# Rebalancing small per-batch work across GPSIMD, ScalarE and VectorE: layernorm spread, q/k evacuation and the gate-weight copy

A Trainium2 kernel in raw Bass, reviewed for correctness before it was run.

## The reference

~~~python
import numpy as np
import jax
import jax.numpy as jnp
def _softmax(x, axis=-1):
    return jax.nn.softmax(x, axis=axis)
def _gelu(x):
    return jax.nn.gelu(x, approximate=True)
def _silu(x):
    return jax.nn.silu(x)
def _sigmoid(x):
    return jax.nn.sigmoid(x)
def _layernorm(x, axis=-1, eps=1e-05):
    m = jnp.mean(x, axis=axis, keepdims=True)
    v = jnp.var(x, axis=axis, keepdims=True)
    return (x - m) / jnp.sqrt(v + eps)
def _scatter_add(tgt, idx, src, axis=0):
    return tgt.at[idx].add(src)
def _segment_sum(src, seg, n):
    return jax.ops.segment_sum(src, seg, n)
kernel_name = 'mk_seq_preln_d1_jaxref_r8_ad2240'
def setup_inputs(seed: int=0):
    np.random.seed(seed)
    _w = jnp.asarray
    def _L0_attn_setup():
        import jax, jax.numpy as jnp
        import numpy as np
        B, S, D, H, R = (2, 256, 128, 16, 64)
        HD = D // H
        VOCAB = 2 * R + 1
        key = jax.random.key(seed)
        ks = jax.random.split(key, 7)
        s = 0.02
        return {'x': jax.random.normal(ks[0], (B, S, D), jnp.float32), 'W_qkv': jax.random.normal(ks[1], (D, 3 * D), jnp.float32) * s, 'b_qkv': jnp.zeros((3 * D,), jnp.float32), 'W_out': jax.random.normal(ks[2], (D, D), jnp.float32) * s, 'b_out': jnp.zeros((D,), jnp.float32), 'rel_emb_k': jax.random.normal(ks[3], (VOCAB, HD), jnp.float32) * s, 'rel_emb_v': jax.random.normal(ks[4], (VOCAB, HD), jnp.float32) * s}
    _L0_attn_in = _L0_attn_setup()
    def _L0_ffn_setup():
        import jax, jax.numpy as jnp
        import numpy as np
        NUM_EXPERTS = 8
        TOP_K = 2
        key = jax.random.key(seed)
        ks = jax.random.split(key, 5)
        B, L, E, H, N = (2, 256, 128, 256, NUM_EXPERTS)
        return {'x': jax.random.normal(ks[0], (B, L, E), dtype=jnp.float32), 'gate_kernel': jax.random.normal(ks[1], (E, N), dtype=jnp.float32) / np.sqrt(E), 'w0_kernel': jax.random.normal(ks[2], (N, E, H), dtype=jnp.float32) / np.sqrt(E), 'w1_kernel': jax.random.normal(ks[3], (N, E, H), dtype=jnp.float32) / np.sqrt(E), 'wo_kernel': jax.random.normal(ks[4], (N, H, E), dtype=jnp.float32) / np.sqrt(H)}
    _L0_ffn_in = _L0_ffn_setup()
    _d = {'L0_attn_x': _L0_attn_in['x'], 'L0_attn_W_qkv': _L0_attn_in['W_qkv'], 'L0_attn_b_qkv': _L0_attn_in['b_qkv'], 'L0_attn_W_out': _L0_attn_in['W_out'], 'L0_attn_b_out': _L0_attn_in['b_out'], 'L0_attn_rel_emb_k': _L0_attn_in['rel_emb_k'], 'L0_attn_rel_emb_v': _L0_attn_in['rel_emb_v'], 'L0_ffn_gate_kernel': _L0_ffn_in['gate_kernel'], 'L0_ffn_w0_kernel': _L0_ffn_in['w0_kernel'], 'L0_ffn_w1_kernel': _L0_ffn_in['w1_kernel'], 'L0_ffn_wo_kernel': _L0_ffn_in['wo_kernel']}
    _x0 = _d['L0_attn_x']
    _d['L0_attn_x'] = jax.random.normal(jax.random.fold_in(jax.random.key(seed), 1), (32, 256, 128), dtype=_x0.dtype)
    del _x0
    return _d
def reference(L0_attn_x, L0_attn_W_qkv, L0_attn_b_qkv, L0_attn_W_out, L0_attn_b_out, L0_attn_rel_emb_k, L0_attn_rel_emb_v, L0_ffn_gate_kernel, L0_ffn_w0_kernel, L0_ffn_w1_kernel, L0_ffn_wo_kernel):
    def _L0_attn_ref(x, W_qkv, b_qkv, W_out, b_out, rel_emb_k, rel_emb_v):
        import jax, jax.numpy as jnp
        import numpy as np
        B, S, D, H, R = (2, 256, 128, 16, 64)
        HD = D // H
        VOCAB = 2 * R + 1
        b, s, d = x.shape
        hd = d // H
        idx = jnp.arange(s)
        dist = jnp.clip(idx[None, :] - idx[:, None], -R, R) + R
        pe_k = rel_emb_k[dist]
        pe_v = rel_emb_v[dist]
        qkv = (x @ W_qkv + b_qkv).reshape(b, s, 3, H, hd)
        qkv = jnp.transpose(qkv, (2, 0, 3, 1, 4))
        q, k, v = (qkv[0], qkv[1], qkv[2])
        q = q / jnp.sqrt(jnp.asarray(hd, x.dtype))
        score = jnp.einsum('bhqd,bhkd->bhqk', q, k) + jnp.einsum('bhqd,qkd->bhqk', q, pe_k)
        attn = jax.nn.softmax(score, axis=-1)
        ctx = jnp.einsum('bhqk,bhkd->bhqd', attn, v) + jnp.einsum('bhqk,qkd->bhqd', attn, pe_v)
        ctx = jnp.transpose(ctx, (0, 2, 1, 3)).reshape(b, s, d)
        return ctx @ W_out + b_out
    def _L0_ffn_ref(x, gate_kernel, w0_kernel, w1_kernel, wo_kernel):
        import jax, jax.numpy as jnp
        import numpy as np
        NUM_EXPERTS = 8
        TOP_K = 2
        B, L, E = x.shape
        gate_logits = jnp.einsum('ble,en->bln', x, gate_kernel)
        top_k_weights, top_k_indices = jax.lax.top_k(gate_logits, TOP_K)
        softmax_probs = jax.nn.softmax(top_k_weights.astype(jnp.float32), axis=-1)
        weights = jnp.zeros_like(gate_logits)
        b_idx = jnp.arange(B)[:, None, None]
        l_idx = jnp.arange(L)[:, None]
        weights = weights.at[b_idx, l_idx, top_k_indices].set(softmax_probs)
        layer_w0 = jnp.einsum('ble,neh->blnh', x, w0_kernel)
        layer_w1 = jnp.einsum('ble,neh->blnh', x, w1_kernel)
        layer_mult = jax.nn.silu(layer_w0) * layer_w1
        intermediate = jnp.einsum('blnh,nhe->blne', layer_mult, wo_kernel)
        output = jnp.einsum('blne,bln->ble', intermediate, weights)
        return output
    x = L0_attn_x
    x = x + _L0_attn_ref(_layernorm(x, axis=-1), L0_attn_W_qkv, L0_attn_b_qkv, L0_attn_W_out, L0_attn_b_out, L0_attn_rel_emb_k, L0_attn_rel_emb_v)
    x = x + _L0_ffn_ref(_layernorm(x, axis=-1), L0_ffn_gate_kernel, L0_ffn_w0_kernel, L0_ffn_w1_kernel, L0_ffn_wo_kernel)
    return x
_drawn_inputs = setup_inputs
def setup_inputs(seed=0):
    import zlib
    import numpy as np
    out = dict(_drawn_inputs(seed))
    spreads = {'L0_attn_b_qkv': (0.0, 0.1), 'L0_attn_b_out': (0.0, 0.1)}
    factors = {'L0_attn_W_qkv': 4.046, 'L0_attn_rel_emb_k': 32.378, 'L0_attn_rel_emb_v': 4.447}
    for name, (base, spread) in spreads.items():
        noise = np.random.default_rng([zlib.crc32(name.encode()), seed]).standard_normal(out[name].shape)
        drawn = base * np.exp(spread * noise) if base else spread * noise
        out[name] = jnp.asarray(drawn.astype(out[name].dtype))
    for name, factor in factors.items():
        out[name] = (out[name] * factor).astype(out[name].dtype)
    return out
~~~

## The kernel before

This version passed the check below.

Parts that the change does not touch are left out, as marked.

~~~python
from contextlib import ExitStack
import numpy as np
import concourse.bass as bass
from concourse import mybir
from concourse.alu_op_type import AluOpType as ALU
F32 = mybir.dt.float32
F32R = mybir.dt.float32r
U32 = mybir.dt.uint32
ACT = mybir.ActivationFunctionType
AX = mybir.AxisListType
P = 128
NB, S, D = 32, 256, 128
H, HD = 16, 8
R = 64
NC = S // P
UH = 8
HU = 4
NU = NB * H // UH
NE, HID = 8, 256
NM = HID // P
BT = 512
NK = NB * S // BT
WIN = R + P
PITCH = WIN + P
VS = 32
EPS = 1e-5
BIG = 3.0e38
def counted(eng, reg, count):
    if isinstance(count.v, int):
        return count.v
# ... lines 31 to 41 left out
def layer_program(nc, x, w_qkv, w_out, gate, w0, w1, wo, bqk, bv, bout, ek_win, ek_ref, ev_rows, ev_edge,
                  ident_in, sel_in, pick_in, iota_in, mask_in, out):
    ctx = ExitStack()
    with ctx:
        def sb(name, shape, dt=F32):
            return ctx.enter_context(nc.sbuf_tensor(name, shape, dt))
        def bank(name):
            return ctx.enter_context(nc.psum_tensor(name, [P, 512], F32))
        def sem(name):
            return ctx.enter_context(nc.semaphore(name))
# ... lines 52 to 134 left out
        lscr = nc.dram_tensor("lscr", [2, NC, P, HU, PITCH], F32, kind="Internal").ap()
        pscr = nc.dram_tensor("pscr", [2, NC, P, HU, PITCH], F32, kind="Internal").ap()
        x1d = nc.dram_tensor("x1d", [NB * S, D], F32, kind="Internal").ap()
        CST, IST = P * HU * PITCH, HU * PITCH
# ... lines 139 to 187 left out
        LOOP = (4, 15)
        LAST = NK + 2
# ... lines 190 to 198 left out
        def _(sp):
# ... lines 200 to 202 left out
            for dst, src in ((ident[:, :], ident_in), (iota[:, :], iota_in), (mask[:, :], mask_in),
# ... lines 204 to 206 left out
                sp.dma_start(dst, src).then_inc(s_const, 16)
            sp.wait_ge(s_zero, 1)
            zv = sneg[:, 0, :, :].rearrange("p c (h m) -> p (c h) m", h=2)
            for half in range(2):
# ... lines 211 to 217 left out
            def store_l(u, half):
# ... lines 219 to 221 left out
                sp.wait_ge(s_margin, 16 * 8)
                sp.wait_ge(s_l, ready0)
                if u.i >= 1:
                    sp.wait_ge(s_br[half], ready1)
                for c, at in ((0, 0), (1, P)):
                    sp.dma_start(lscr[half, c, :, :, at:at + WIN], lrow[:, half, c, :, :]).then_inc(s_lw[half], 16)
            def load_bias(u, half):
# ... lines 229 to 231 left out
                sp.wait_ge(s_margin, 16 * 8)
                sp.wait_ge(s_lw[half], ready0)
                if u.i >= 1:
                    sp.wait_ge(s_ttr, ready1)
                heads = slice(HU * half, HU * half + HU)
                for c in range(NC):
                    sp.dma_start(bias[:, c, heads, R * c:R * c + WIN], by_key(half, c)).then_inc(s_br[half], 16)
            def store_p(u, half, par):
                ready0 = counted(sp, counts[0], u * 16 + 8 * (half + 1))
                if u.i >= 1:
                    ready1 = counted(sp, counts[1], u * 32)
                sp.wait_ge(s_margin, 16 * 8)
                sp.wait_ge(s_exp, ready0)
                if u.i >= 1:
                    sp.wait_ge(s_pr[half], ready1)
                heads = slice(HU * half, HU * half + HU)
                for c, at in ((0, P - 1), (1, 0)):
                    sp.dma_start(pscr[half, c, :, :, at:at + WIN],
                                 prob[:, par, c, heads, R * c:R * c + WIN]).then_inc(s_pw[half], 16)
            def load_prel(u, half):
# ... lines 252 to 255 left out
                sp.wait_ge(s_margin, 16 * 8)
                sp.wait_ge(s_pw[half], ready0)
                if u.i >= 1:
                    sp.wait_ge(s_rt_ps, ready1)
                    sp.wait_ge(s_tail, ready2)
                heads = slice(HU * half, HU * half + HU)
# ... lines 262 to 266 left out
            def body(t):
                for s in range(4):
                    u = t * 4 + s
                    for n in range(UH):
# ... lines 271 to 310 left out
                        k = t - 3
                        if s in (1, 2) and 0 <= k.i < NK:
                            if s == 1 and n == 1:
                                ready0 = counted(sp, counts[0], k * 32 + 32)
                                if k.i >= 1:
                                    ready1 = counted(sp, counts[1], k * 16)
                                sp.wait_ge(s_margin, 16 * 8)
                                sp.wait_ge(s_x1w, ready0)
                                if k.i >= 1:
                                    sp.wait_ge(s_out, ready1)
                                sp.dma_start(xo[:, :, :], x1_kv[k.v]).then_inc(s_xo, 16)
                            if s == 2 and n == 0:
                                ready = counted(sp, counts[0], k + 1)
                                sp.wait_ge(s_margin, 16 * 8)
                                sp.wait_ge(s_fin, ready)
                                sp.dma_start(out_v[k.v], xo[:, :, :]).then_inc(s_out, 16)
            iterations(sp, body)
            sp.wait_ge(s_x1w, 16 * NB)
            sp.wait_ge(s_out, 16 * NK)
        @block.gpsimd
        def _(gp_):
            counts = [gp_.alloc_register(f"gp__count{i}") for i in range(3)]
            gp_.memset(sneg[:, 0, :, :], 0.0).then_inc(s_zero, 1)
            def spread(b):
                if b.i >= 1:
                    ready0 = counted(gp_, counts[0], b * 2)
                ready1 = counted(gp_, counts[1], b * 2 + 2)
                gp_.wait_ge(s_zero, 1)
                if b.i >= 1:
                    gp_.wait_ge(s_xn, ready0)
                gp_.wait_ge(s_mv, ready1)
                gp_.tensor_scalar(vare[:, :], mv[:, :, 1], EPS, None, ALU.add).then_inc(s_ve, 1)
                gp_.wait_ge(s_ve, (b + 1).v)
                gp_.tensor_tensor(rstd[:, :], vare[:, :], mhalf[:, :], ALU.pow).then_inc(s_rs, 1)
            gp_.memset(mhalf[:, :], -0.5).then_inc(s_mh, 1)
            gp_.wait_ge(s_mh, 1)
            spread(Num(0, 0))
            gp_.wait_ge(s_boot, 1)
            def body(t):
                for s in range(4):
                    for n in range(UH):
                        q = s * UH + n
                        if s % 2 == 0:
                            b = t * 2 + s // 2 + 1
                            if n == 0 and b.i < NB:
                                spread(b)
                            pb = t * 2 + s // 2 - 2
                            if n == 2 and 0 <= pb.i < NB:
                                if pb.i >= 1:
                                    ready0 = counted(gp_, counts[0], pb * 2)
                                ready1 = counted(gp_, counts[1], pb * 2 + 2)
                                gp_.wait_ge(s_zero, 1)
                                if pb.i >= 1:
                                    gp_.wait_ge(s_xn2, ready0)
                                gp_.wait_ge(s_mv2, ready1)
                                gp_.tensor_scalar(vare2[:, :], mv2[:, :, 1], EPS, None, ALU.add).then_inc(s_ve2, 1)
                                gp_.wait_ge(s_ve2, (pb + 1).v)
                                gp_.tensor_tensor(rstd2[:, :], vare2[:, :], mhalf[:, :], ALU.pow).then_inc(s_rs2, 1)
                        else:
                            pb = t * 2 + (s - 3) // 2
                            par = ((s - 3) // 2) % 2
                            if 0 <= pb.i < NB:
                                if n == 2:
                                    gp_.wait_ge(s_tail, (pb * 8 + 8).v)
                                    if pb.i >= 1:
                                        gp_.wait_ge(s_t2, (pb * 2).v)
                                    for c in range(NC):
                                        gp_.tensor_tensor(t1[:, c, :].rearrange("p (h d) -> p h d", d=HD),
                                                          tail[:, par, c, :].unsqueeze(2).to_broadcast([P, H, HD]),
                                                          ev_tail[:, c, :].rearrange("p (h d) -> p h d", d=HD),
                                                          ALU.mult).then_inc(s_t1, 1)
                                if n in (4, 5):
                                    c = n - 4
                                    gp_.wait_ge(s_t3, (pb * 2 + c + 1).v)
                                    gp_.tensor_tensor(cn[:, c, :], t3[:, c, :], edge[:, 1 - c, :],
                                                      ALU.add).then_inc(s_cn, 1)
                                if n == 6:
                                    gp_.wait_ge(s_xr, (pb * 16 + 16).v)
                                    if pb.i == 0:
                                        gp_.wait_ge(s_const2, 16 * 4)
                                    gp_.tensor_tensor(xb[:, :, :], xb[:, :, :],
                                                      bout_sb[:, :].unsqueeze(1).to_broadcast([P, NC, D]),
                                                      ALU.add).then_inc(s_xb, 1)
                        k = t - 1
                        if s == 3 and n == 6 and 0 <= k.i < NK:
                            ready0 = counted(gp_, counts[0], k * 2 + 2)
                            if k.i >= 1:
                                ready1 = counted(gp_, counts[1], k * NE)
                            gp_.wait_ge(s_zero, 1)
                            gp_.wait_ge(s_ws, ready0)
                            if k.i >= 1:
                                gp_.wait_ge(s_wb_ps, ready1)
                            gp_.tensor_copy(ww[:, :], ws[:, :]).then_inc(s_ww, 1)
                        if t.i == 0 and s < 2 and n == 4:
                            w_hi, w_lo = (w[:, s, :, :].rearrange("p n h -> p (n h)") for w in (w01_hi, w01_lo))
                            gp_.wait_ge(s_stage, 16 * (s + 1))
                            gp_.tensor_copy(w_hi, stage).then_inc(s_part, 1)
                            gp_.wait_ge(s_part, 2 * s + 1)
                            gp_.tensor_tensor(w_lo, stage, w_hi.bitcast(F32), ALU.subtract).then_inc(s_part, 1)
                        k = t - 2
                        if 0 <= k.i < NK and q % 2 == 1:
                            kp = k * (NE * NM) + q // 2
                            gp_.wait_ge(s_ag, (kp + 1).v)
                            gp_.wait_ge(s_we, (k * NE + (q // 4 + 1)).v)
                            gp_.tensor_tensor(th, th, we[:, (q // 4) % 2, :], ALU.mult).then_inc(s_agw, 1)
            iterations(gp_, body)
        @block.tensor
        def _(pe):
# ... lines 419 to 424 left out
            def rows_T(b):
                lx_free()
                pe.wait_ge(s_xn, (b * 2 + 2).v)
                for c in range(NC):
                    last = tr(LX[:, P * c:P * c + P], xn[:, c, :], ident[:, :])
                last.then_inc(s_xnT_ps, 1)
                lx[0] = [(s_xnT, b + 1)]
            def project(b):
                lx_free()
                pe.wait_ge(s_xnT, (b + 1).v)
                for w in range(2):
                    last = mm(LX[:, S * w:S * w + S], wqkv_sb[:, D * w:D * w + D], xnT[:, :], start=True, stop=True)
                last.then_inc(s_qk_ps, 1)
                lx[0] = [(s_qk32, b * 2 + 2)]
            def stack(b, g):
                lx_free()
                pe.wait_ge(s_hi, (b + 1).v)
                pe.wait_ge(s_lo, (b + 1).v)
                for w in range(2):
                    mm(LX[:, S * w:S * w + S], sel[:, 4 * g + 2 * w, :], qk_hi[:, w, :], start=True, stop=False)
# ... lines 445 to 475 left out
            def transposes(u, upar, n):
# ... lines 477 to 484 left out
                last.then_inc(s_pt_ps, 1)
            def band_transposes(u, n, spread):
                if u.i > 0 or n > 0:
                    pe.wait_ge(s_rt, (u * UH + n).v)
                if spread is not None and spread.i > 0:
                    pe.wait_ge(s_we, spread.v)
                if n % 4 == 0:
                    pe.wait_ge(s_pr[n // 4], (u * 32 + 32).v)
# ... lines 493 to 545 left out
            def body(t):
# ... lines 547 to 550 left out
                for s in range(4):
                    u = t * 4 + s
                    half = s % 2
                    for n in range(UH):
# ... lines 555 to 642 left out
                        kf = t - 3
                        if s == 1 and n == 7 and 0 <= kf.i < NK:
                            lx_free()
                            pe.wait_ge(s_oT, (kf + 1).v)
                            for i in range(4):
                                last = tr(LX[:, P * i:P * i + P], oT[:, P * i:P * i + P], ident[:, :])
                            last.then_inc(s_f_ps, 1)
                            lx[0] = [(s_fin, kf + 1)]
                        ko, po = (k, q // 2 - 1) if q > 0 else (k - 1, NE * NM - 1)
                        if q % 2 == 0 and 0 <= ko.i < NK:
                            pe.wait_ge(s_ug, (ko * (NE * NM) + (po + 1)).v)
                            if po == 0 and ko.i > 0:
# ... lines 655 to 657 left out
                        for kk, ee in ([(k, q // 4 + 1)] if q % 4 == 1 and q < 28 else [(k + 1, 0)] if q == 31 else []):
                            if 0 <= kk.i < NK:
                                x_e = kk * NE + ee
                                if u.i - 1 < NU and u.i >= 1:
# ... lines 662 to 664 left out
                                if ee == 0:
                                    pe.wait_ge(s_ww, (kk + 1).v)
                                mm(RT[:, :], pick[:, ee, :], ww[:, :], start=True, stop=True).then_inc(s_wb_ps, 1)
                                rt_spread = x_e + 1
                        if 0 <= v.i < NU and n % 2 == 1:
                            context(v, batches, ((s - 1) // 2) % 2, (s + 1) % 2, n - 1)
            iterations(pe, body)
        @block.scalar
        def _(act):
            f = nc.scalar.activation
            def take_xnT(b):
                act.wait_ge(s_xnT_ps, (b + 1).v)
                if b.i >= 1:
                    act.wait_ge(s_v_ps, (b * 1).v)
                if b.i >= 3:
                    act.wait_ge(s_op_ps, (b - 2).v)
                f(xnT[:, :], LX[:, 0:S], ACT.Copy).then_inc(s_xnT, 1)
            def hi_parts(b):
                act.wait_ge(s_qk32, (b * 2 + 2).v)
                if b.i >= 1:
                    act.wait_ge(s_stk_ps, (b * 4).v)
                f(qk_hi[:, :, :], qk32[:, :, :], ACT.Copy).then_inc(s_hi, 1)
            def take_stack(b, par, g):
                act.wait_ge(s_stk_ps, (b * 4 + g + 1).v)
                f(qk[:, par, g, :, :], LX[:, :].rearrange("p (w s) -> p w s", w=2), ACT.Copy).then_inc(s_stk, 1)
            take_xnT(Num(0, 0))
            hi_parts(Num(0, 0))
            act.wait_ge(s_boot, 1)
            for g in range(4):
                take_stack(Num(0, 0), 0, g)
            def body(t):
                for s in range(4):
                    u = t * 4 + s
                    for n in range(UH):
                        q = s * UH + n
                        k = t - 2
                        if q == 1 and 0 <= t.i - 3 < NK:
                            act.wait_ge(s_wo, ((t - 3) * 16 + 16).v)
                            if t.i > 3:
                                act.wait_ge(s_f_ps, (t - 3).v)
                            f(oT, OB[:, :], ACT.Copy).then_inc(s_oT, 1)
                        if q % 2 == 1 and 0 <= k.i < NK:
                            kp = k * 16 + q // 2
                            act.wait_ge(s_h0, (kp + 1).v)
                            if kp.i > 0:
                                act.wait_ge(s_ug, (kp * 1).v)
                            f(th, H0[:, :], ACT.Tanh, scale=0.5).then_inc(s_th, 1)
                        if s % 2 == 0 and n == 4 and (t * 2 + s // 2 + 1).i < NB:
                            hi_parts(t * 2 + s // 2 + 1)
# ... lines 714 to 722 left out
                        kn = t - 1
                        if q == 31 and 0 <= kn.i < NK:
                            act.wait_ge(s_xs, (kn * 2 + 2).v)
                            if kn.i >= 1:
                                act.wait_ge(s_h1, (kn * 16).v)
                            f(xw_hi[:, :], xs[:, :], ACT.Copy).then_inc(s_xw_hi, 1)
                        if u.i < NU:
# ... lines 730 to 733 left out
                            for c in range(NC):
                                act.wait_ge(s_ttr, (u * 16 + 2 * n + c + 1).v)
                                f(prob[:, s % 2, c, n, :], sneg[:, n % 2, c, :], ACT.Exp,
                                  bias=nmax[:, n % 2, c:c + 1], scale=-1.0).then_inc(s_exp, 1)
                        for kk, ee in ([(k, q // 4 + 1)] if q % 4 == 1 and q < 28 else [(k + 1, 0)] if q == 31 else []):
                            if 0 <= kk.i < NK:
                                x_e = kk * NE + ee
                                act.wait_ge(s_wb_ps, (x_e + 1).v)
                                if x_e.i >= 2:
                                    act.wait_ge(s_agw, ((x_e - 1) * NM).v)
                                f(we[:, ee % 2, :], RT[:, :], ACT.Copy).then_inc(s_we, 1)
                        if 0 <= v.i < NU and n == UH - 1:
                            act.wait_ge(s_pv, (v * UH + UH).v)
                            if s % 2 == 1 and v.i >= 2:
                                act.wait_ge(s_cx_ps, ((t * 2 + (s - 3) // 2) * 2 + 2).v)
                            g = 2 * ((s + 1) % 2)
                            f(cT[:, g:g + 2, :], PV[:, :].rearrange("p (g s) -> p g s", g=2), ACT.Copy).then_inc(s_cT, 1)
                        if s % 2 == 0:
                            b = t * 2 + s // 2 + 1
                            par = (s // 2 + 1) % 2
                            if b.i < NB:
                                if n == 1:
                                    take_xnT(b)
                                if n == 5:
                                    take_stack(b, par, 0)
                            pb = t * 2 + s // 2 - 2
                            if 0 <= pb.i < NB:
                                o = BT // 2 * ((s // 2) % 2)
                                if n == 2:
                                    act.wait_ge(s_xs_ps, (pb + 1).v)
                                    if pb.i >= 2:
                                        act.wait_ge(s_xw_hi, ((t - 2) + 1).v)
                                        act.wait_ge(s_xw_lo, ((t - 2) + 1).v)
                                    f(xs[:, o:o + S], LX[:, 0:S], ACT.Copy).then_inc(s_xs, 1)
                                if n == 6:
                                    act.wait_ge(s_gd, (pb + 1).v)
                                    f(ge[:, :], gd[:, :], ACT.Exp).then_inc(s_ge, 1)
                        else:
# ... lines 772 to 776 left out
                            if 0 <= pb.i < NB and n == 6:
                                act.wait_ge(s_cnT_ps, (pb + 1).v)
                                act.wait_ge(s_v_ps, (pb + 3).v if pb.i + 2 < NB else NB)
                                f(cnT[:, :], LX[:, 0:S], ACT.Copy).then_inc(s_cnT, 1)
                            pb = t * 2 + (s - 1) // 2 - 2
                            if 0 <= pb.i < NB and n == 5:
                                o = BT // 2 * (((s - 1) // 2) % 2)
                                act.wait_ge(s_ws_ps, (pb + 1).v)
                                if pb.i >= 2:
                                    act.wait_ge(s_ww, ((t - 2) + 1).v)
                                f(ws[:, o:o + S], LX[0:2 * NE, 0:S], ACT.Copy).then_inc(s_ws, 1)
            iterations(act, body)
        @block.vector
        def _(dve):
            counts = [dve.alloc_register(f"dve_count{i}") for i in range(3)]
            V = nc.vector
# ... lines 793 to 798 left out
            def aggregate(b):
                ready0 = counted(dve, counts[0], b * 2 + 2)
                if b.i >= 1:
                    ready1 = counted(dve, counts[1], b * 2)
                dve.wait_ge(s_const, 16 * 12)
                dve.wait_ge(s_st, ready0)
                if b.i >= 1:
                    dve.wait_ge(s_xn, ready1)
                for c in range(NC):
                    V.bn_aggr(mv[:, c, :], stat[:, c, :]).then_inc(s_mv, 1)
            def normalise(b, par):
                dve.wait_ge(s_rs, (b + 1).v)
                if b.i >= 1:
                    dve.wait_ge(s_xnT_ps, (b * 1).v)
                for c in range(NC):
                    V.tensor_scalar(xn[:, c, :], xt[:, par, c, :], mv[:, c, 0:1], rstd[:, c:c + 1],
                                    ALU.subtract, ALU.mult).then_inc(s_xn, 1)
            def take_qk(b):
                dve.wait_ge(s_qk_ps, (b + 1).v)
                if b.i >= 1:
                    dve.wait_ge(s_lo, (b * 1).v)
                    dve.wait_ge(s_hi, (b * 1).v)
                V.tensor_scalar(qk32[:, 0, :], LX[:, 0:S], bqk_sb[:, 0:1], float(HD) ** -0.5,
                                ALU.add, ALU.mult).then_inc(s_qk32, 1)
                V.tensor_scalar(qk32[:, 1, :], LX[:, S:2 * S], bqk_sb[:, 1:2], None, ALU.add).then_inc(s_qk32, 1)
            def lo_parts(b):
                dve.wait_ge(s_hi, (b + 1).v)
                if b.i >= 1:
                    dve.wait_ge(s_stk_ps, (b * 4).v)
                V.tensor_tensor(qk_lo[:, :, :], qk32[:, :, :], qk_hi[:, :, :].bitcast(F32),
                                ALU.subtract).then_inc(s_lo, 1)
            def take_stack(b, par, g):
                dve.wait_ge(s_stk_ps, (b * 4 + g + 1).v)
                V.tensor_copy(qk[:, par, g, :, :], LX[:, :].rearrange("p (w s) -> p w s", w=2)).then_inc(s_stk, 1)
            def take_values(b, par):
                dve.wait_ge(s_v_ps, (b + 1).v)
                if b.i >= 2:
                    dve.wait_ge(s_pv, ((b - 1) * 16).v)
                V.tensor_tensor(val[:, par, :, :, 0:HD],
                                LX[:, 0:2 * D].rearrange("p (c h d) -> p c h d", c=NC, d=HD),
                                bv_sb[:, :].rearrange("p (h d) -> p h d", d=HD).unsqueeze(1).to_broadcast([P, NC, H, HD]),
                                ALU.add).then_inc(s_v, 1)
            def take_l(u, n):
                dve.wait_ge(s_l_ps, (u * UH + n + 1).v)
                if n % 4 == 0 and u.i >= 1:
                    dve.wait_ge(s_lw[n // 4], (u * 32).v)
                V.tensor_copy(lrow[:, n // 4, :, n % 4, :],
                              LX[:, 0:2 * WIN].rearrange("p (c w) -> p c w", c=NC)).then_inc(s_l, 1)
            b0 = Num(0, 0)
            sums(b0, b0 + 1, 0)
            aggregate(b0)
            V.memset(val[:, :, :, :, :], 0.0).then_inc(s_const_dve, 1)
            V.memset(ev[:, :, :], 0.0).then_inc(s_const_dve, 1)
            normalise(b0, 0)
            V.memset(bias[:, 0, :, WIN:S], 0.0)
            V.memset(bias[:, 1, :, 0:R], 0.0).then_inc(s_const_dve, 1)
            dve.wait_ge(s_const_dve, 3)
            V.memset(val[:, :, :, :, HD:HD + 1], 1.0)
# ... lines 857 to 859 left out
            for c in range(NC):
                V.tensor_scalar(ek_w[:, c, :], ek_w[:, c, :], ek_r[:, c:c + 1], None,
                                ALU.subtract).then_inc(s_const_dve, 1)
            dve.wait_ge(s_const_dve, 5)
            V.tensor_copy(ek_hi[:, :, :], ek_w[:, :, :]).then_inc(s_const_dve, 1)
            dve.wait_ge(s_const_dve, 6)
            V.tensor_tensor(ek_w[:, :, :], ek_w[:, :, :], ek_hi[:, :, :].bitcast(F32),
                            ALU.subtract).then_inc(s_const_dve, 1)
            V.tensor_scalar(ek_hi[:, :, :], ek_hi[:, :, :].bitcast(F32), mask[:, 0:1], None,
                            ALU.mult).then_inc(s_const_dve, 1)
            dve.wait_ge(s_const_dve, 8)
            V.scalar_tensor_tensor(ek[:, :, :], ek_w[:, :, :], mask[:, 1:2], ek_hi[:, :, :].bitcast(F32),
                                   ALU.mult, ALU.add)
            for c in range(NC):
                V.tensor_tensor(ev[:, c, 0:HD], ev_r[:, :], edge[:, 1 - c, 0:HD], ALU.subtract)
                V.tensor_tensor(ev_tail[:, c, :], edge[:, c, :], edge[:, 1 - c, :],
                                ALU.subtract).then_inc(s_const_dve, 1)
            V.memset(cn[:, :, :], 0.0).then_inc(s_boot, 1)
            take_qk(b0)
            lo_parts(b0)
            sums(b0 + 1, b0 + 1, 1)
            aggregate(b0 + 1)
            take_values(b0, 0)
            for n in range(UH):
                take_l(b0, n)
            def head_logits(u, n):
                ready0 = counted(dve, counts[0], u * UH + n + 1)
                if n % 4 == 0:
                    ready1 = counted(dve, counts[1], u * 32 + 32)
                if u.i > 0 or n > 1:
                    ready2 = counted(dve, counts[2], u * 16 + 2 * n - 2)
                dve.wait_ge(s_const, 16 * 12)
                dve.wait_ge(s_s, ready0)
                if n % 4 == 0:
                    dve.wait_ge(s_br[n // 4], ready1)
                if u.i > 0 or n > 1:
                    dve.wait_ge(s_exp, ready2)
                for c in range(NC):
                    V.tensor_tensor_reduce(out=sneg[:, n % 2, c, :], in0=SB_[:, S * c:S * c + S],
                                           in1=bias[:, c, n, :], scale=-1.0, scalar=BIG,
                                           op0=ALU.add, op1=ALU.min,
                                           accum_out=nmax[:, n % 2, c:c + 1]).then_inc(s_ttr, 1)
            def tails(u, slot, n, prev, at):
# ... lines 903 to 905 left out
                h0 = UH * ((slot + 1) % 2) + HU * hf
                if prev is not None and prev.i > 0:
                    dve.wait_ge(s_t1, prev.v)
                V.tensor_reduce(tail[:, bp, at // P, h0:h0 + HU],
                                prel[:, at // P, HU * hf:HU * hf + HU, at:at + R],
                                AX.X, ALU.add).then_inc(s_tail, 1)
            def x1_stats(b):
                dve.wait_ge(s_x1, (b + 1).v)
# ... lines 914 to 944 left out
            def gate_sum(b):
                dve.wait_ge(s_ge, (b + 1).v)
                V.tensor_scalar(gs[:, :], ge[:, :], 2.0, 2.0, ALU.mult, ALU.add).then_inc(s_gs, 1)
            def gate_first(b):
                dve.wait_ge(s_gs, (b + 1).v)
# ... lines 950 to 960 left out
            def gate_weights(b):
                dve.wait_ge(s_oh, (b * 4 + 4).v)
                V.tensor_tensor(wf[:, :, :], wa[:, :, :], wb[:, :, :], ALU.add).then_inc(s_wf, 1)
            def gate_hi(b):
                dve.wait_ge(s_wf, (b + 1).v)
# ... lines 966 to 972 left out
            EVEN = {(1, 0): x1_stats, (1, 1): x1_aggr, (2, 0): x1_normalise, (5, 0): gate_top, (5, 1): gate_place,
                    (6, 0): gate_place_float, (7, 0): gate_sum, (7, 1): gate_first}
            ODD = {(0, 0): gate_second, (0, 1): gate_one_hot, (1, 0): gate_weights, (1, 1): gate_hi, (2, 0): gate_lo}
            def context_sum(b, c):
# ... lines 977 to 985 left out
                V.tensor_tensor(t2[:, c, :].rearrange("p (h d) -> p h d", d=HD), rows[:, :, 0:HD],
                                t1[:, c, :].rearrange("p (h d) -> p h d", d=HD), ALU.add).then_inc(s_t2, 1)
            def context_scale(b, c):
                i = b * 2 + c
# ... lines 990 to 994 left out
            def body(t):
                for s in range(4):
                    u = t * 4 + s
                    v = u - 1
                    even = s % 2 == 0
                    b = t * 2 + s // 2 + 1
                    par = (s // 2 + 1) % 2
                    pb = t * 2 + s // 2 - 2
                    cb = t * 2 + (s - 3) // 2
                    for n in range(UH):
                        q = s * UH + n
                        k = t - 2
                        def small(half_step):
                            stage = (EVEN if even else ODD).get((n, half_step))
                            if stage is not None and 0 <= pb.i < NB:
                                stage(pb)
                            if not even and 0 <= cb.i < NB and half_step == 0 and n in (4, 5):
                                context_scale(cb, n - 4)
                            if even and b.i < NB and (n, half_step) == (4, 1):
                                lo_parts(b)
                            if even and b.i < NB and (n, half_step) == (0, 1):
                                normalise(b, par)
                            nb = b + 1
                            if not even and nb.i < NB and (n, half_step) == (6, 0):
                                sums(nb, t + 2, (par + 1) % 2)
                            if not even and nb.i < NB and (n, half_step) == (7, 0):
                                aggregate(nb)
                            if 0 <= v.i < NU and n in (1, 5):
                                prev = (t * 2 + (s - 1) // 2) * 2 - 2 if v.i >= 4 and n == 1 and not even else None
                                tails(v, s, n, prev, P * half_step)
                        ko, po = (k, q // 2 - 1) if q > 0 else (k - 1, NE * NM - 1)
                        if q % 2 == 0 and 0 <= ko.i < NK:
                            kp = ko * 16 + po
                            dve.wait_ge(s_agw, (kp + 1).v)
                            dve.wait_ge(s_h1, (kp + 1).v)
                            if kp.i >= 1:
                                dve.wait_ge(s_wo, (kp * 1).v)
                            V.tensor_tensor(ug, th, H1[:, :], ALU.mult).then_inc(s_ug, 1)
                        if q % 2 == 1 and 0 <= k.i < NK:
                            kp = k * 16 + q // 2
                            dve.wait_ge(s_th, (kp + 1).v)
                            V.scalar_tensor_tensor(th, th, 1.0, H0[:, :], ALU.add,
                                                   ALU.mult).then_inc(s_ag, 1)
                        if u.i + 1 < NU:
                            take_l(u + 1, n)
                        small(0)
                        if u.i < NU:
                            head_logits(u, n)
                        small(1)
                        if even and b.i < NB:
                            if n == 3:
                                take_qk(b)
                            if n == 6:
                                take_stack(b, par, 1)
                        if even and 0 <= pb.i < NB:
                            if n == 0:
                                dve.wait_ge(s_op_ps, (pb + 1).v)
                                dve.wait_ge(s_xb, (pb + 1).v)
                                if pb.i >= 1:
                                    dve.wait_ge(s_x1w, (pb * 16).v)
                                    dve.wait_ge(s_xn2, (pb * 2).v)
                                V.tensor_tensor(x1[:, :, :], LX[:, 0:2 * D].rearrange("p (c d) -> p c d", c=NC),
                                                xb[:, :, :], ALU.add).then_inc(s_x1, 1)
                            if n == 4:
                                dve.wait_ge(s_g_ps, (pb + 1).v)
                                V.tensor_copy(lg[:, :, :], LX[:, 0:2 * NE].rearrange("p (c e) -> p c e", c=NC)) \
                                    .then_inc(s_lg, 1)
                        if not even and b.i < NB:
                            if n == 1:
                                take_stack(b, par, 3)
                            if n == 2:
                                take_values(b, par)
                        if not even and 0 <= cb.i < NB and n in (3, 4):
                            context_sum(cb, n - 3)
                        kf = t - 3
                        if s == 1 and n == 7 and 0 <= kf.i < NK:
                            dve.wait_ge(s_f_ps, (kf + 1).v)
                            dve.wait_ge(s_xo, (kf * 16 + 16).v)
                            V.tensor_tensor(xo[:, :, :], LX[:, :].rearrange("p (j d) -> p j d", d=D), xo[:, :, :],
                                            ALU.add).then_inc(s_fin, 1)
                        kn = t - 1
                        if q == 31 and 0 <= kn.i < NK:
                            dve.wait_ge(s_xw_hi, (kn + 1).v)
                            V.tensor_tensor(xw_lo[:, :], xs[:, :], xw_hi[:, :].bitcast(F32),
                                            ALU.subtract).then_inc(s_xw_lo, 1)
            iterations(dve, body)
def kernel(L0_attn_x, L0_attn_W_qkv, L0_attn_b_qkv, L0_attn_W_out, L0_attn_b_out, L0_attn_rel_emb_k,
# ... lines 1082 to 1094 left out
    ev_edge = c_(np.stack([np.broadcast_to(np.tile(rv[r], H), (P, D)) for r in (0, 2 * R)], axis=1))
# ... lines 1096 to 1117 left out
    aps = [nc.dram_tensor(n, a.shape, mybir.dt.from_np(a.dtype), kind="ExternalInput").ap() for n, a in arrays.items()]
    out = nc.dram_tensor("out", (NB * S, D), F32, kind="ExternalOutput").ap()
# ... lines 1120 to 1123 left out
~~~

## The change

The change shortens the waits on the layernorm and q/k path and relieves GPSIMD. `spread` runs earlier, at `n == 7` of odd steps with batch 1 done before the loop, so `rstd` is ready when `normalise` needs it, and `sums` and `aggregate` move up to match. The q/k evacuation is split: VectorE takes q with its scale and bias, and ScalarE takes k through `ACT.Identity` with a bias. The copy of `ws` into `ww` moves from GPSIMD to VectorE.

~~~diff
--- before.py
+++ after.py
@@ -344,17 +344,15 @@
                 gp_.tensor_tensor(rstd[:, :], vare[:, :], mhalf[:, :], ALU.pow).then_inc(s_rs, 1)
             gp_.memset(mhalf[:, :], -0.5).then_inc(s_mh, 1)
             gp_.wait_ge(s_mh, 1)
             spread(Num(0, 0))
+            spread(Num(1, 1))
             gp_.wait_ge(s_boot, 1)
             def body(t):
                 for s in range(4):
                     for n in range(UH):
                         q = s * UH + n
                         if s % 2 == 0:
-                            b = t * 2 + s // 2 + 1
-                            if n == 0 and b.i < NB:
-                                spread(b)
                             pb = t * 2 + s // 2 - 2
                             if n == 2 and 0 <= pb.i < NB:
                                 if pb.i >= 1:
                                     ready0 = counted(gp_, counts[0], pb * 2)
@@ -366,8 +364,11 @@
                                 gp_.tensor_scalar(vare2[:, :], mv2[:, :, 1], EPS, None, ALU.add).then_inc(s_ve2, 1)
                                 gp_.wait_ge(s_ve2, (pb + 1).v)
                                 gp_.tensor_tensor(rstd2[:, :], vare2[:, :], mhalf[:, :], ALU.pow).then_inc(s_rs2, 1)
                         else:
+                            nb = t * 2 + s // 2 + 2
+                            if n == 7 and nb.i < NB:
+                                spread(nb)
                             pb = t * 2 + (s - 3) // 2
                             par = ((s - 3) // 2) % 2
                             if 0 <= pb.i < NB:
                                 if n == 2:
@@ -390,18 +391,8 @@
                                         gp_.wait_ge(s_const2, 16 * 4)
                                     gp_.tensor_tensor(xb[:, :, :], xb[:, :, :],
                                                       bout_sb[:, :].unsqueeze(1).to_broadcast([P, NC, D]),
                                                       ALU.add).then_inc(s_xb, 1)
-                        k = t - 1
-                        if s == 3 and n == 6 and 0 <= k.i < NK:
-                            ready0 = counted(gp_, counts[0], k * 2 + 2)
-                            if k.i >= 1:
-                                ready1 = counted(gp_, counts[1], k * NE)
-                            gp_.wait_ge(s_zero, 1)
-                            gp_.wait_ge(s_ws, ready0)
-                            if k.i >= 1:
-                                gp_.wait_ge(s_wb_ps, ready1)
-                            gp_.tensor_copy(ww[:, :], ws[:, :]).then_inc(s_ww, 1)
                         if t.i == 0 and s < 2 and n == 4:
                             w_hi, w_lo = (w[:, s, :, :].rearrange("p n h -> p (n h)") for w in (w01_hi, w01_lo))
                             gp_.wait_ge(s_stage, 16 * (s + 1))
                             gp_.tensor_copy(w_hi, stage).then_inc(s_part, 1)
@@ -678,8 +669,14 @@
                     act.wait_ge(s_v_ps, (b * 1).v)
                 if b.i >= 3:
                     act.wait_ge(s_op_ps, (b - 2).v)
                 f(xnT[:, :], LX[:, 0:S], ACT.Copy).then_inc(s_xnT, 1)
+            def take_k(b):
+                act.wait_ge(s_qk_ps, (b + 1).v)
+                if b.i >= 1:
+                    act.wait_ge(s_lo, (b * 1).v)
+                    act.wait_ge(s_hi, (b * 1).v)
+                f(qk32[:, 1, :], LX[:, S:2 * S], ACT.Identity, bias=bqk_sb[:, 1:2], scale=1.0).then_inc(s_qk32, 1)
             def hi_parts(b):
                 act.wait_ge(s_qk32, (b * 2 + 2).v)
                 if b.i >= 1:
                     act.wait_ge(s_stk_ps, (b * 4).v)
@@ -687,8 +684,9 @@
             def take_stack(b, par, g):
                 act.wait_ge(s_stk_ps, (b * 4 + g + 1).v)
                 f(qk[:, par, g, :, :], LX[:, :].rearrange("p (w s) -> p w s", w=2), ACT.Copy).then_inc(s_stk, 1)
             take_xnT(Num(0, 0))
+            take_k(Num(0, 0))
             hi_parts(Num(0, 0))
             act.wait_ge(s_boot, 1)
             for g in range(4):
                 take_stack(Num(0, 0), 0, g)
@@ -753,8 +751,10 @@
                             par = (s // 2 + 1) % 2
                             if b.i < NB:
                                 if n == 1:
                                     take_xnT(b)
+                                if n == 3:
+                                    take_k(b)
                                 if n == 5:
                                     take_stack(b, par, 0)
                             pb = t * 2 + s // 2 - 2
                             if 0 <= pb.i < NB:
@@ -812,16 +812,15 @@
                     dve.wait_ge(s_xnT_ps, (b * 1).v)
                 for c in range(NC):
                     V.tensor_scalar(xn[:, c, :], xt[:, par, c, :], mv[:, c, 0:1], rstd[:, c:c + 1],
                                     ALU.subtract, ALU.mult).then_inc(s_xn, 1)
-            def take_qk(b):
+            def take_q(b):
                 dve.wait_ge(s_qk_ps, (b + 1).v)
                 if b.i >= 1:
                     dve.wait_ge(s_lo, (b * 1).v)
                     dve.wait_ge(s_hi, (b * 1).v)
                 V.tensor_scalar(qk32[:, 0, :], LX[:, 0:S], bqk_sb[:, 0:1], float(HD) ** -0.5,
                                 ALU.add, ALU.mult).then_inc(s_qk32, 1)
-                V.tensor_scalar(qk32[:, 1, :], LX[:, S:2 * S], bqk_sb[:, 1:2], None, ALU.add).then_inc(s_qk32, 1)
             def lo_parts(b):
                 dve.wait_ge(s_hi, (b + 1).v)
                 if b.i >= 1:
                     dve.wait_ge(s_stk_ps, (b * 4).v)
@@ -874,9 +873,9 @@
                 V.tensor_tensor(ev[:, c, 0:HD], ev_r[:, :], edge[:, 1 - c, 0:HD], ALU.subtract)
                 V.tensor_tensor(ev_tail[:, c, :], edge[:, c, :], edge[:, 1 - c, :],
                                 ALU.subtract).then_inc(s_const_dve, 1)
             V.memset(cn[:, :, :], 0.0).then_inc(s_boot, 1)
-            take_qk(b0)
+            take_q(b0)
             lo_parts(b0)
             sums(b0 + 1, b0 + 1, 1)
             aggregate(b0 + 1)
             take_values(b0, 0)
@@ -1014,12 +1013,17 @@
                                 lo_parts(b)
                             if even and b.i < NB and (n, half_step) == (0, 1):
                                 normalise(b, par)
                             nb = b + 1
-                            if not even and nb.i < NB and (n, half_step) == (6, 0):
+                            if not even and nb.i < NB and (n, half_step) == (5, 1):
                                 sums(nb, t + 2, (par + 1) % 2)
-                            if not even and nb.i < NB and (n, half_step) == (7, 0):
+                            if not even and nb.i < NB and (n, half_step) == (6, 1):
                                 aggregate(nb)
+                            if s == 3 and (n, half_step) == (6, 0) and 0 <= (t - 1).i < NK:
+                                dve.wait_ge(s_ws, (t * 2).v)
+                                if (t - 1).i >= 1:
+                                    dve.wait_ge(s_wb_ps, ((t - 1) * NE).v)
+                                V.tensor_copy(ww[:, :], ws[:, :]).then_inc(s_ww, 1)
                             if 0 <= v.i < NU and n in (1, 5):
                                 prev = (t * 2 + (s - 1) // 2) * 2 - 2 if v.i >= 4 and n == 1 and not even else None
                                 tails(v, s, n, prev, P * half_step)
                         ko, po = (k, q // 2 - 1) if q > 0 else (k - 1, NE * NM - 1)
@@ -1042,9 +1046,9 @@
                             head_logits(u, n)
                         small(1)
                         if even and b.i < NB:
                             if n == 3:
-                                take_qk(b)
+                                take_q(b)
                             if n == 6:
                                 take_stack(b, par, 1)
                         if even and 0 <= pb.i < NB:
                             if n == 0:
~~~

## The check

The check is the build for the chip, then a run in the instruction-level simulator with its race detector on. The run must end, and the outputs must be finite and agree with the reference within bounds. The ways it can end:

A. it passes
B. a data race: two accesses to the same memory (SBUF, PSUM or DRAM) that nothing orders, a PSUM bank conflict among them
C. a semaphore race: a wait that different increments can meet, or an increment or clear that is not ordered with a wait and can change what the wait sees
D. deadlock or hang: instructions wait on each other for ever, whether the build finds the cycle, the simulator stops, or the run times out
E. NaN or inf turns up in an output or on the way
F. wrong values: finite, but they differ from the reference by more than the check allows
G. a read of memory that was never written or still holds another tile's data, or an access out of bounds
H. the build refuses the kernel: no space, an operand or instruction that the hardware rules do not allow, or a check of the builder such as low-precision accumulation
I. the chip stops the program with an error

## The review, before the run

**LX bank, `take_q` against `take_k` (least trusted).** `project(b)` writes q into `LX[:, 0:S]` and k into `LX[:, S:2 * S]`. `bank()` allocates `[P, 512]` F32, which is 2 KiB per partition, so both halves share one PSUM bank on all four quadrants.

Before the change, VectorE alone drained that fill. Now VectorE reads columns 0–255 and ScalarE reads columns 256–511. Both wait on `s_qk_ps >= b + 1`, plus `s_lo` and `s_hi` at `b`. `take_q` waits for nothing from `take_k(b)`, and `take_k` waits for nothing from `take_q(b)`. The `s_ttr` wait of the exponentials only orders `head_logits(u, 3)` before `take_k`, and `take_q` comes after that on VectorE.

The Trainium skill's PSUM page says two engines on one bank and quadrant collide even when both read and the columns are disjoint. Elsewhere each visible LX fill has one consumer; `take_stack` alternates whole fills between the engines. A wait on `s_qk32 >= 2b + 1` in `take_k`, with the DVE increment first, would have closed this.

**LX reuse.** The PE's next fill waits for `(s_qk32, b * 2 + 2)`, which needs both drains. Safe.

**`s_qk32` counts.** Each batch gives one increment from VectorE and one from ScalarE, in either order. The visible waits are all at `2b + 2`. Batch `b+1` cannot increment early: `take_q(b+1)` needs `s_hi >= b + 1`, and `take_k(b+1)` follows `hi_parts(b)` in ScalarE order. The total is sound, although the two increments are unordered with each other.

**`qk32`.** `hi_parts` waits for both halves. `lo_parts` waits on `s_hi`, so it sees the ScalarE half transitively. Overwriting waits on `s_lo` and `s_hi` at `b`. Safe.

**`bqk_sb` read by ScalarE.** There is no direct `s_const` wait. The chain is `aggregate` (waits `s_const, 16 * 12`), `s_mv`, GPSIMD, `s_rs`, `normalise`, `s_xn`, PE, ScalarE. Sixteen constants split as 12 and 4 put `bqk` most plausibly in the first group, though the list is partly hidden. `Identity` with scale 1 matches the old add.

**Deadlock around `take_k`.** It sits at the end of ScalarE `n == 3`. The next blocking item, `hi_parts` at `n == 4`, already needed the same projection, so no new cycle appears. In the preamble it follows `take_xnT(0)`, which feeds `project(0)`.

**`spread`.** The preamble does batches 0 and 1. Trip t does `2t+2` at `s=1` and `2t+3` at `s=3`, so every batch to 31 appears once. `spread(nb)` needs `s_mv >= 2nb + 2` from `aggregate(nb)` at `(6, 1)` of the same odd step, before VectorE reaches `n == 7`. `rstd` and `vare` reuse is covered by `s_xn >= 2nb`. The preamble call needs `aggregate(b0 + 1)`, which needs nothing later from GPSIMD.

**`sums` at `(5, 1)`, `aggregate` at `(6, 1)`.** The order between them is kept. `normalise(nb-1)` ran at `(0, 1)` of the preceding even step. `sums` now precedes the `n == 5` second tail; a hidden SP wait could matter here, but the load should be much earlier.

**`ww` on VectorE.** At `s == 3`, `s_ws >= 2t` is met by ScalarE's `n == 5` copy of batch `2t-1`. `s_wb_ps >= (t-1)*8` is met at `q = 25` (`s=3, n=1`). At `t = 16` the wait is 32 of 32 batches. ScalarE's `s_ww >= t-1` before rewriting `ws` still holds. The PE reads `ww` at `q == 31`. LX serialises `ws` with nearby logits fills, so a cycle is unlikely.

**Shapes and numerics.** They match the old operands, and the same values reach `ww`. No fresh uninitialised read appears.

The main doubt is whether the detector counts two reads as a bank conflict; the code itself leaves them unordered.

A 0.33, B 0.48, C 0.07, D 0.06, E 0.01, F 0.02, G 0.01, H 0.01, I 0.01

Forecast: B

## The result

The version failed with a data race.

~~~text
PsumBankConflict: PSUM bank conflict (core 0): DVE READ(lx_b) and the earlier Activation READ(lx_b) both use PSUM bank 1, partitions 0-31, and nothing orders them: the earlier instruction is Activation instruction #2 and engine DVE is only synchronized with Activation instructions through #1. Two engines may not access one 2048-byte PSUM bank within the same 32-partition quadrant at the same time, reads included and whether or not their bytes overlap (here partitions 0-127 on Activation and 0-127 on DVE): the bank is one single-ported RAM per partition and the hardware does not arbitrate. On trn2 the NEFF runs to completion and NRT reports TRAINIUM_NC_ERROR_TYPE_PSUM_COLLISION (NRT_EXEC_COMPLETED_WITH_ERR, code 1004), a colliding read can return corrupted data and a colliding Activation or DVE write is mostly dropped; measured for every pairing of a PE write, an Activation read or write and a DVE read or write in one block, clean across quadrants and across banks. Order the two with a semaphore wait, or put them on different banks. (neuron-cc's scheduler fences such pairs, in a pass concourse does not run; Tile serializes the accesses to each PSUM bank.)
Prior Instruction I-8431 : ACT Activation wait:S[s_qk_ps]>=1 out=[dt.float32@qk32_set+256:[[512, 128], [1, 256]]] in=[dt.float32@lx_b_set+256:[[512, 128], [1, 256]], dt.float32@bqk_sb_set+1:[[2, 128], [1, 1]], 1, 0] func=ActivationFunctionType.Identity  update:S[s_qk32]++1
Current Instruction I-11463 : DVE TensorScalarPtr wait:S[s_qk_ps]>=1 out=[dt.float32@qk32_set:[[512, 128], [1, 256]]] in=[dt.float32@lx_b_set:[[512, 128], [1, 256]], dt.float32@bqk_sb_set:[[2, 128], [1, 1]], 0.3535533905932738] op0=AluOpType.add reverse0=False op1=AluOpType.mult reverse1=False apply_transpose=False is_tensor_scalar_addr=False is_scalar_tensor_tensor=False is_tensor_tensor_scan=False negate_second_output=False  update:S[s_qk32]++1
~~~

## The repair

A later version passed the same check. Against the failing version:

~~~diff
--- before.py
+++ after.py
@@ -664,34 +664,27 @@
         def _(act):
             f = nc.scalar.activation
             def take_xnT(b):
                 act.wait_ge(s_xnT_ps, (b + 1).v)
                 if b.i >= 1:
                     act.wait_ge(s_v_ps, (b * 1).v)
                 if b.i >= 3:
                     act.wait_ge(s_op_ps, (b - 2).v)
                 f(xnT[:, :], LX[:, 0:S], ACT.Copy).then_inc(s_xnT, 1)
-            def take_k(b):
-                act.wait_ge(s_qk_ps, (b + 1).v)
-                if b.i >= 1:
-                    act.wait_ge(s_lo, (b * 1).v)
-                    act.wait_ge(s_hi, (b * 1).v)
-                f(qk32[:, 1, :], LX[:, S:2 * S], ACT.Identity, bias=bqk_sb[:, 1:2], scale=1.0).then_inc(s_qk32, 1)
             def hi_parts(b):
                 act.wait_ge(s_qk32, (b * 2 + 2).v)
                 if b.i >= 1:
                     act.wait_ge(s_stk_ps, (b * 4).v)
                 f(qk_hi[:, :, :], qk32[:, :, :], ACT.Copy).then_inc(s_hi, 1)
             def take_stack(b, par, g):
                 act.wait_ge(s_stk_ps, (b * 4 + g + 1).v)
                 f(qk[:, par, g, :, :], LX[:, :].rearrange("p (w s) -> p w s", w=2), ACT.Copy).then_inc(s_stk, 1)
             take_xnT(Num(0, 0))
-            take_k(Num(0, 0))
             hi_parts(Num(0, 0))
             act.wait_ge(s_boot, 1)
             for g in range(4):
                 take_stack(Num(0, 0), 0, g)
             def body(t):
                 for s in range(4):
                     u = t * 4 + s
                     for n in range(UH):
                         q = s * UH + n
@@ -746,20 +739,18 @@
                                 act.wait_ge(s_cx_ps, ((t * 2 + (s - 3) // 2) * 2 + 2).v)
                             g = 2 * ((s + 1) % 2)
                             f(cT[:, g:g + 2, :], PV[:, :].rearrange("p (g s) -> p g s", g=2), ACT.Copy).then_inc(s_cT, 1)
                         if s % 2 == 0:
                             b = t * 2 + s // 2 + 1
                             par = (s // 2 + 1) % 2
                             if b.i < NB:
                                 if n == 1:
                                     take_xnT(b)
-                                if n == 3:
-                                    take_k(b)
                                 if n == 5:
                                     take_stack(b, par, 0)
                             pb = t * 2 + s // 2 - 2
                             if 0 <= pb.i < NB:
                                 o = BT // 2 * ((s // 2) % 2)
                                 if n == 2:
                                     act.wait_ge(s_xs_ps, (pb + 1).v)
                                     if pb.i >= 2:
                                         act.wait_ge(s_xw_hi, ((t - 2) + 1).v)
@@ -807,25 +798,26 @@
                 for c in range(NC):
                     V.bn_aggr(mv[:, c, :], stat[:, c, :]).then_inc(s_mv, 1)
             def normalise(b, par):
                 dve.wait_ge(s_rs, (b + 1).v)
                 if b.i >= 1:
                     dve.wait_ge(s_xnT_ps, (b * 1).v)
                 for c in range(NC):
                     V.tensor_scalar(xn[:, c, :], xt[:, par, c, :], mv[:, c, 0:1], rstd[:, c:c + 1],
                                     ALU.subtract, ALU.mult).then_inc(s_xn, 1)
-            def take_q(b):
+            def take_qk(b):
                 dve.wait_ge(s_qk_ps, (b + 1).v)
                 if b.i >= 1:
                     dve.wait_ge(s_lo, (b * 1).v)
                     dve.wait_ge(s_hi, (b * 1).v)
                 V.tensor_scalar(qk32[:, 0, :], LX[:, 0:S], bqk_sb[:, 0:1], float(HD) ** -0.5,
                                 ALU.add, ALU.mult).then_inc(s_qk32, 1)
+                V.tensor_scalar(qk32[:, 1, :], LX[:, S:2 * S], bqk_sb[:, 1:2], None, ALU.add).then_inc(s_qk32, 1)
             def lo_parts(b):
                 dve.wait_ge(s_hi, (b + 1).v)
                 if b.i >= 1:
                     dve.wait_ge(s_stk_ps, (b * 4).v)
                 V.tensor_tensor(qk_lo[:, :, :], qk32[:, :, :], qk_hi[:, :, :].bitcast(F32),
                                 ALU.subtract).then_inc(s_lo, 1)
             def take_stack(b, par, g):
                 dve.wait_ge(s_stk_ps, (b * 4 + g + 1).v)
                 V.tensor_copy(qk[:, par, g, :, :], LX[:, :].rearrange("p (w s) -> p w s", w=2)).then_inc(s_stk, 1)
@@ -868,19 +860,19 @@
                             ALU.mult).then_inc(s_const_dve, 1)
             dve.wait_ge(s_const_dve, 8)
             V.scalar_tensor_tensor(ek[:, :, :], ek_w[:, :, :], mask[:, 1:2], ek_hi[:, :, :].bitcast(F32),
                                    ALU.mult, ALU.add)
             for c in range(NC):
                 V.tensor_tensor(ev[:, c, 0:HD], ev_r[:, :], edge[:, 1 - c, 0:HD], ALU.subtract)
                 V.tensor_tensor(ev_tail[:, c, :], edge[:, c, :], edge[:, 1 - c, :],
                                 ALU.subtract).then_inc(s_const_dve, 1)
             V.memset(cn[:, :, :], 0.0).then_inc(s_boot, 1)
-            take_q(b0)
+            take_qk(b0)
             lo_parts(b0)
             sums(b0 + 1, b0 + 1, 1)
             aggregate(b0 + 1)
             take_values(b0, 0)
             for n in range(UH):
                 take_l(b0, n)
             def head_logits(u, n):
                 ready0 = counted(dve, counts[0], u * UH + n + 1)
                 if n % 4 == 0:
@@ -1041,19 +1033,19 @@
                                                    ALU.mult).then_inc(s_ag, 1)
                         if u.i + 1 < NU:
                             take_l(u + 1, n)
                         small(0)
                         if u.i < NU:
                             head_logits(u, n)
                         small(1)
                         if even and b.i < NB:
                             if n == 3:
-                                take_q(b)
+                                take_qk(b)
                             if n == 6:
                                 take_stack(b, par, 1)
                         if even and 0 <= pb.i < NB:
                             if n == 0:
                                 dve.wait_ge(s_op_ps, (pb + 1).v)
                                 dve.wait_ge(s_xb, (pb + 1).v)
                                 if pb.i >= 1:
                                     dve.wait_ge(s_x1w, (pb * 16).v)
                                     dve.wait_ge(s_xn2, (pb * 2).v)
~~~

## Which parts matter

Each of these was run through the same check:

- only the part of the repair at lines 688 to 688 (from `take_k(Num(0, 0))`) of the failing version: deadlocked ("DeadlockException: Deadlock detected! / simulate(): machine quiescent with 9 timeline(s) still parked — deadlock: /   core 0 I-11463: parked on SemWait { wait: SyncWait { sync_type: semaphore, id: 119, ant_name: Some("s_hi"), wait_mode: sem_ge_imm, wait_value: Some(1), wait_reg: None }, receive_overhead_ns: 7 }")
- only the part of the repair at lines 755 to 756 (from `if n == 3:`) of the failing version: failed with a data race, as before
- only the part of the repair at lines 823 to 823 (from `def lo_parts(b):`) of the failing version: failed with a data race, as before
- the repair without its part at lines 673 to 678 (from `def take_k(b):`) of the failing version: passed the check
- the repair without its part at lines 823 to 823 (from `def lo_parts(b):`) of the failing version: deadlocked ("DeadlockException: Deadlock detected! / simulate(): machine quiescent with 9 timeline(s) still parked — deadlock: /   core 0 I-11419: parked on SemWait { wait: SyncWait { sync_type: semaphore, id: 119, ant_name: Some("s_hi"), wait_mode: sem_ge_imm, wait_value: Some(1), wait_reg: None }, receive_overhead_ns: 7 }")

## Why

The fault is the split of one PSUM evacuation over two engines. `project(b)` writes both products into `LX`, q in columns 0–255 and k in columns 256–511, and then raises `s_qk_ps` once. A `bank()` tensor is `[P, 512]` in F32, which is 2048 bytes per partition, so both halves lie in one bank.

After the change, `take_q` on VectorE reads `LX[:, 0:S]` and `take_k` on ScalarE reads `LX[:, S:2 * S]`. Both open with a wait for `s_qk_ps` at `b + 1`. For `b >= 1` both also wait for `s_lo` and `s_hi` at `b`, which concern the previous batch. Neither waits for anything the other does in batch `b`.

The tool reports the batch-0 pair, since both instructions carry `wait:S[s_qk_ps]>=1`. The ScalarE one is the `Identity` read at offset 256, from `take_k(Num(0, 0))`. The VectorE one is the q read with scale 0.3535533905932738, from `take_q(b0)`.

The message says VectorE is synchronized with ScalarE only through instruction #1. The code agrees. `take_xnT(Num(0, 0))` comes first on ScalarE and raises `s_xnT`; `project` on the tensor engine waits for it, and `s_qk_ps` carries that order to VectorE. `take_k` is #2, after that chain. The bytes are disjoint and both accesses are reads, but the rule is per bank and 32-partition quadrant.

The repair gives both halves back to VectorE. Three pieces do the work.
- Deleting `take_k(Num(0, 0))` removes the ScalarE read that the message names.
- Deleting the `take_k(b)` call at `n == 3` removes the same read in the loop.
- Restoring the second `V.tensor_scalar` in `take_qk` evacuates k again and supplies the second `s_qk32` increment.

The runs of parts fit this. With only the loop call removed, or only the VectorE k line added, the race stays, because the first ScalarE read is still there.

With only the `take_k(Num(0, 0))` part, the kernel deadlocks on `s_hi` at 1. In ScalarE's order `hi_parts(Num(0, 0))` then stands directly after `take_xnT(Num(0, 0))`, and it waits for `s_qk32` at 2. In VectorE's order `take_q(b0)` comes before `lo_parts(b0)` and gives a single increment. `hi_parts` therefore never completes, `s_hi` stays 0, and waits on it such as the one in `lo_parts(b0)` never pass. The full repair without the VectorE k line deadlocks on the same wait, by the same count.

The full repair passes with the body of `take_k` left in place, so that definition without a call is harmless. Renaming `take_q` to `take_qk` only goes with the rest.

This is a cure and does not merely silence the check: with one reader per fill, both reads are on VectorE, and the bank rule is about two engines. The earlier `spread`, the moved `sums` and `aggregate`, and the `ww` copy on VectorE all remain in the passing version, so they are not the cause.

No run reached the loop pair. The part that removes only the preamble call stops in the deadlock first. By the code, the pair at `n == 3` lacks an order in the same way, but that is not run.

A repair that keeps the split would make `take_k` wait for `s_qk32` at `2b + 1`, so that the k read follows the q read; this is not run. Whether the two unordered increments of `s_qk32` would have drawn a report of their own is also not settled.

## On a chip

It can do harm on the chip whenever the two reads overlap in time: the Trainium skill's PSUM page reports a ScalarE read beside a VectorE read of one bank and quadrant, disjoint columns included, as raising the collision error with status 1004 and mostly returning wrong data, which here would be q or k. Whether these particular reads overlap was not run on hardware; the code shows only that nothing keeps them apart and that both are released by the same `s_qk_ps` count.

## The review in hindsight

The forecast was B, and the named place is the one the tool reports. The deciding step was to size the bank and then look for an edge in each direction: "`take_q` waits for nothing from `take_k(b)`, and `take_k` waits for nothing from `take_q(b)`."

Two flaws remain. The review closed with "The main doubt is whether the detector counts two reads as a bank conflict" and left 0.33 for a pass, although it had already stated the rule that two reads on disjoint columns collide. Once the missing edge was established, little supported that much doubt.

It also worked out the ordering with the loop's `head_logits(u, 3)` and named the preamble call of `take_k` only under deadlock, although its general argument for `b` covers batch 0. The first conflict was the preamble pair. There the short chain `take_xnT`, `project`, `s_qk_ps` shows directly that VectorE is ordered after ScalarE's first instruction and not its second.

The review's reasoning that the `spread`, `aggregate` and `ww` moves were sound is supported by the repaired version, which keeps them and passes.

## What to carry to other kernels

When one engine's evacuation of a PSUM bank is split between VectorE and ScalarE, disjoint columns and read-only access do not make it safe; the two accesses need a semaphore edge, different banks or different 32-partition quadrants. A shared wait on the producer orders both readers after the write and says nothing about one reader against the other. When such work moves back, move its semaphore increment with it, because a wait that counts two increments per batch hangs on one.
